# A change to a kernel

A Trainium2 kernel in raw Bass. Each change is traced through the code before it is run; then its result is given, and at the end why.

## The inputs

From the reference program:

~~~python
kernel_name = 'mk_sandwich_d1_jaxref_r2_9c4913'
~~~

The reference program's inputs, by name, type and shape:

~~~text
L0_attn_x: float32 [4, 2048, 512]
L0_attn_Wq: float32 [512, 512]
L0_attn_Wk: float32 [512, 512]
L0_attn_Wv: float32 [512, 512]
L0_attn_Wg: float32 [512, 512]
L0_attn_Wb: float32 [512, 512]
L0_attn_Wa: float32 [16, 512]
L0_attn_dt_bias: float32 [16]
L0_attn_A_log: float32 [16]
L0_attn_norm_w: float32 [32]
L0_attn_Wo: float32 [512, 512]
L0_attn_bo: float32 [512]
L0_ffn_col_emb: float32 [16, 512]
L0_ffn_gate_w1: float32 [512, 256]
L0_ffn_gate_b1: float32 [256]
L0_ffn_gate_w2: float32 [256, 16]
L0_ffn_gate_b2: float32 [16]
L0_ffn_W_cols: float32 [16, 512, 128]
L0_ffn_b_cols: float32 [16, 128]
L0_ffn_proj_w: float32 [2048, 512]
L0_ffn_proj_b: float32 [512]
L0_ffn_ln_g: float32 [512]
L0_ffn_ln_b: float32 [512]
~~~

## The kernel

This version passes the check below. Parts that the changes do not touch are left out, as marked.

~~~python
import math
from collections import Counter
from contextlib import ExitStack
import concourse.bass as bass
from concourse import mybir
F32 = mybir.dt.float32
I32 = mybir.dt.int32
U32 = mybir.dt.uint32
ALU = mybir.AluOpType
ACT = mybir.ActivationFunctionType
AX = mybir.AxisListType
B, L, D = 4, 2048, 512
H, DH = 16, 32
P = 128
KD = D // P
HP = P // DH
T = 64
NT = L // T
BL = P // T
TB = B // BL
BT = B * T
C = DH
NC = T // C
CS = C // 2
ROWGAP = 16
G = KD * B
NP = 5
E, N = 16, 128
HID = 256
ROWS = B * L
XSW = D + 4
SHARE = ROWS + 2 * P
PADROW = E // 2 * SHARE
# ... lines 34 to 38 left out
NEG = -1.0e30
WID = [CS - 1 - s for s in range(CS - 1)]
GU = G // 2
NW = 3
PAIRS_IN = 16 * HP
# ... lines 44 to 57 stand in the diff
        self.eng, self.sem, self.s, self.sent, self.n = eng, sem, s, sent, 0
    def __call__(self, ins, signal=None, behind=0, hold=False):
# ... lines 60 to 67 left out
        if behind is not None:
            self.eng.wait_ge(self.sem, self.n - behind)
    def hold(self, signal, behind=0):
        self.eng.wait_ge(self.s[signal], self.sent[signal] - behind)
def sandwich_kernel(nc, x, w_in, wa, dt_bias, a_log, norm_w, wo, bo, col_emb, gw1, gb1, gw2, gb2,
                    w_cols, b_cols, proj_w, proj_b, ln_g, ln_b,
                    c_sq, c_sel, c_mask, c_iota, c_pad, c_tok, c_row, c_col, out, xs_dram):
    with ExitStack() as ctx:
        def sb(name, shape, dt=F32):
            return ctx.enter_context(nc.sbuf_tensor(name, shape, dt))
        def ps(name, shape):
            return ctx.enter_context(nc.psum_tensor(name, shape, F32))
        def sem(name):
            return ctx.enter_context(nc.semaphore(name))
        squares = sb("squares", [P, 5, P])
        ident, blk1, ucum, ustrict, ones = (squares[:, i, :] for i in range(5))
        mask = sb("mask", [P, C])
        iota = sb("iota", [P, E])
        w_sb = sb("w_sb", [P, KD, NP * D])
        wa_sb = sb("wa_sb", [P, KD, H])
        dtb = sb("dtb", [P, H])
        neg_a = sb("neg_a", [P, H])
        nw = sb("nw", [P, 1])
# ... lines 91 to 93 left out
        bo_sb = sb("bo_sb", [P, D])
# ... lines 95 to 100 left out
        eps6 = sb("eps6", [P, 1])
        lnq = sb("lnq", [P, 1])
# ... lines 103 to 109 stand in the diff
        xT = sb("xT", [P, KD, BT])
        stats = sb("stats", [P, TB, 6])
        x_mv, y_mv, x1_mv = (sb(f"{n}_mv", [P, TB, 2]) for n in ("x", "y", "x1"))
        x_rn, y_rn, x1_rn = (sb(f"{n}_rn", [P, 2, TB]) for n in ("x", "y", "x1"))
# ... lines 114 to 116 left out
        alog = sb("alog", [P, 4, TB * H])
        la = sb("la", [P, TB, H])
# ... lines 119 to 128 stand in the diff
        silu = [sb(f"silu{p}", [P, G, T]) for p in range(2)]
        Ak = [sb(f"Ak{c}", [P, 2, G, CS]) for c in range(NC)]
        Aq = [sb(f"Aq{c}", [P, G, C]) for c in range(NC)]
        kqd = [sb(f"kqd{c}", [P, G, 2, C]) for c in range(NC)]
        kd = [sb(f"kd{c}", [P, G, C]) for c in range(NC)]
        delT = [sb(f"delT{c}", [P, G, C]) for c in range(NC)]
# ... lines 135 to 137 left out
        S = sb("S", [P, G, DH])
        Sd = sb("Sd", [P, G, DH])
        Ut = sb("Ut", [P, G, CS])
        oT = sb("oT", [P, G, T])
        ctxT = sb("ctxT", [P, G, T])
# ... lines 143 to 145 left out
        xfT = sb("xfT", [P, KD, BT])
        hT = [pairs[n][:, CS - 1].rearrange("p g t -> p (g t)") for n in range(HID // P)]
        lt = sb("lt", [P, 6, TB, E])
# ... lines 149 to 154 left out
        slotf = sb("slotf", [P, TB])
# ... lines 156 to 163 stand in the diff
        ce = qsq[0][0:E, :]
        tabf = kqd[0][:].rearrange("p g a t -> p (g a t)")[:, 0:6 * P].rearrange("p (n m) -> p n m", n=6)
# ... lines 166 to 188 left out
        at = 0
# ... lines 190 to 196 left out
        tb = in_qr(3, E)
# ... lines 198 to 208 left out
        kkq = ps("kkq", [P, G, 2, C])
        uk = ps("uk", [P, G, C])
        uq = ps("uq", [P, G, C])
        su = ps("su", [P, G, DH])
# ... lines 213 to 217 left out
        dve_step, act_step, pool_step = sem("dve_step"), sem("act_step"), sem("pool_step")
        names = """x_loaded xres_loaded x1_ready store_done
# ... lines 220 to 226 stand in the diff
            xf_ready xfT_full xfT_ready c_ready hid_full h_ready logits_full logits_read lg_ready sig_ready d_ready e_ready
# ... lines 228 to 235 left out
        def take(eng, name, n=1, free=0, use=""):
            seen[eng, name, use] += n
            if seen[eng, name, use] > free:
                eng.wait_ge(s[name], seen[eng, name, use] - free)
        def bank(*use):
            return work[BANK[use]][:]
        def unit(a, hp):
            return a[:, hp * GU:(hp + 1) * GU]
        def flat(a):
            return a.rearrange("p g t -> p (g t)")
        def per_chunk(a):
            return a.rearrange("p (g c t) -> p g c t", g=GU, c=NC)
        pair_rows = nc.dram_tensor("pair_rows", (NC, 2, HP, C, G * CS + ROWGAP), F32, kind="Internal").ap()
        block = ctx.enter_context(nc.Block())
# ... lines 250 to 265 left out
        def _(sp):
            for dst, src in loads:
                sp.dma_start(dst, src).then_inc(loaded, 16)
            def load_tokens(i):
                take(sp, "eg_ready", 2, free=2)
                for bl in range(BL):
                    sp.dma_start(xt[bl * T:(bl + 1) * T], x_v[bl, bass.ds(i, 1)].rearrange("i t b d -> (i t) b d"))\
                        .then_inc(s["x_loaded"], 16)
# ... lines 274 to 299 left out
            def store(i):
                take(sp, "x1_ready", TB)
                for bl in range(BL):
                    sp.dma_start(out_v[bl, bass.ds(i, 1)].rearrange("i t b d -> (i t) b d"), x1[bl * T:(bl + 1) * T])\
                        .then_inc(s["store_done"], 16)
            def step(chain, after, ahead, block, following):
                if chain:
                    fetch_pairs(0, 1)
                if after:
                    load_residual(block)
# ... lines 310 to 322 stand in the diff
                step(1 <= b <= NT, 2 <= b <= NT + 1, b < NT, b - 2, min(b + 1, NT - 1))
                if b == NT:
                    for read in ("q_sq_ready", "v_read", "beta_ready", "gate_used"):
                        sp.wait_ge(s[read], (4 if read == "q_sq_ready" else 2) * NT)
                    for dst, src in ((pad, c_pad), (lg_sb, ln_g.partition_broadcast(P)), (lb_sb, ln_b.partition_broadcast(P))):
                        sp.dma_start(dst, src).then_inc(s["m_pad"], 16)
# ... lines 329 to 345 left out
            for e in range(E):
                behind = nc.sync.value_load(cnt[0:1, e:e + 1], min_val=0, max_val=PADROW)
                sp.dma_start(xs_dram[bass.ds(behind, P)], pad).then_inc(s["m_pad"], 16)
# ... lines 349 to 357 left out
        def _(pe):
            holder, uses = {}, Counter()
            def into(*use):
                before = holder.get(BANK[use])
                if before:
                    pe.wait_ge(s[before[0]], before[1])
# ... lines 364 to 369 stand in the diff
                hg = 2 * hp + half
                for f in range(KD):
                    mm = pe.matmul(w[:, half * BT:(half + 1) * BT], w_sb[:, f, j * D + hg * P:j * D + (hg + 1) * P],
                                   xT[:, f, :], start=(f == 0), stop=(f == KD - 1))
                if half:
                    mm.then_inc(s[name + "_full"], 1)
            def squares_sum(n):
                take(pe, "q_sq_ready")
                w = into("ss", n)
                pe.matmul(w, blk1, qsq[n % 2][:], start=True, stop=True).then_inc(s["ss_full"], 1)
            def turn(name, src, n):
                w = into(name, n)
                for half in range(2):
                    f = 2 * n + half
# ... lines 384 to 431 stand in the diff
            def decays(hp):
# ... lines 433 to 439 left out
                mm.then_inc(s["G_full"], 1)
            def outputs_squares_sum(hp):
                take(pe, "o_sq_ready")
                w = into("rms", hp)
                pe.matmul(w, blk1, osq[hp], start=True, stop=True).then_inc(s["rms_full"], 1)
            def output_projection(tb):
                w = into("wo", tb)
                for hg in range(KD):
                    mm = pe.matmul(w, flat(ctxT[:, hg * B + tb * BL:hg * B + (tb + 1) * BL, :]), wo_sb[:, hg, :],
                                   start=(hg == 0), stop=(hg == KD - 1))
                mm.then_inc(s["wo_full"], 1)
# ... lines 451 to 457 left out
            def gate_logits(tb):
# ... lines 459 to 468 left out
                if tb == TB - 1:
                    mm.then_inc(s["logits_full"], 1)
            def ranks():
# ... lines 472 to 478 left out
                for tb in range(TB):
                    mm = pe.matmul(w[:, TB * E:(TB + 1) * E], ones, ohs[:, tb, :], start=False, stop=(tb == TB - 1),
                                   skip_group_check=True)
# ... lines 482 to 601 stand in the diff
            pe.sem_inc(s["ce_n"], -1)
            for k in range(KD):
                mm = pe.transpose(work[0][:, k * E:(k + 1) * E], ce[:, k * P:(k + 1) * P], ident[0:E, 0:E])
            for k in range(KD):
                mm = pe.transpose(work[0][:, KD * E + k:KD * E + k + 1], pb_sb[0:1, k * P:(k + 1) * P], ident[0:1, 0:1])
            mm.then_inc(s["ce_T"], 1)
            for b in range(NT + 3):
                step((b + 1) % 2, 1 <= b <= NT, 2 <= b <= NT + 1, b < NT, b >= 3)
            def turn_rows(m):
# ... lines 611 to 615 left out
                mm.then_inc(s["m_t"], 1)
            def neurons(m):
# ... lines 618 to 622 left out
                mm.then_inc(s["m_h"], 1)
# ... lines 624 to 639 left out
        def _(act):
# ... lines 641 to 646 stand in the diff
                                              scale=rn[:, 0, tb:tb + 1], bias=rn[:, 1, tb:tb + 1]), ready)
# ... lines 648 to 664 left out
            def length_of_normed(mv, rn):
# ... lines 666 to 673 left out
                act.sem_inc(s["c_ready"], 1)
            def copy_outputs(c):
                take(act, "o_full")
                link(nc.scalar.activation(oT[:, :, c * C:(c + 1) * C], uq[:], ACT.Copy), "uq_free", hold=True)
            def copy_turned(name, dst, n):
# ... lines 679 to 690 stand in the diff
                    .then_inc(s["q_r_ready"], 1)
# ... lines 692 to 698 stand in the diff
                take(act, "diff_ready")
                link(nc.scalar.activation(flat(unit(dec, hp)), flat(unit(dec, hp)), ACT.Exp), "dec_ready")
# ... lines 701 to 730 stand in the diff
                if ahead:
                    take(act, "alpha_read")
# ... lines 733 to 790 stand in the diff
            act.sem_inc(s["setup_v"], -1)
# ... lines 792 to 832 left out
        def _(pool):
            link = Chain(pool, pool_step, s, sent)
            def decay_state(p, c):
                take(pool, "S_ready")
                nc.gpsimd.tensor_tensor(Sd[:], S[:], eg_end[p][:, :, c:c + 1].to_broadcast([P, G, DH]), ALU.mult)\
                    .then_inc(s["Sd_ready"], 1)
# ... lines 839 to 846 stand in the diff
                        a = pairs[j][:, t0, :, t0 + 1:CS]
                        t = c * C + j * CS + t0 + 1
                        ins = nc.gpsimd.tensor_tensor(a, a, beta[:, :, t:t + WID[t0]], ALU.mult)
                    ins.then_inc(s["pr_ready"], 1)
            def step(p, chain, after, ahead, late, added):
# ... lines 852 to 859 left out
                if ahead:
                    take(pool, "la_ready")
                    nc.gpsimd.tensor_copy(lax, la[:].unsqueeze(3).to_broadcast([P, TB, H, DH])).then_inc(s["lax_ready"], 1)
                if after:
                    for hp in range(2):
                        take(pool, "ctx_raw")
                        nc.gpsimd.tensor_tensor(unit(ctxT, hp), unit(ctxT, hp), unit(silu[1 - p], hp), ALU.mult)\
# ... lines 867 to 872 stand in the diff
                    for tb in range(TB):
# ... lines 874 to 890 stand in the diff
                    take(pool, "xres_loaded", 16 * BL)
                    for tb in range(TB):
# ... lines 893 to 900 stand in the diff
                    decay_k_and_q(0)
# ... lines 902 to 948 left out
        def _(dve):
# ... lines 950 to 960 left out
            def token_stats(src, mv, tb, ready):
                link(v.bn_stats(stats[:, tb, :], src[:, tb, :]))
                link(v.bn_aggr(mv[:, tb, :], stats[:, tb, :]), ready if tb == TB - 1 else None)
# ... lines 964 to 967 left out
            def decay_products(c):
                take(dve, "kkq_full")
                d = dec[:, :, c * C:(c + 1) * C]
                link(v.tensor_tensor(Ak[c][:].rearrange("p j g t -> p g j t"),
# ... lines 972 to 992 stand in the diff
                link(v.transpose(delT[c][:], uk[:]), "delT_ready")
            def add_to_state():
                take(dve, "su_full")
                take(dve, "Sd_ready")
                link(v.tensor_tensor(S[:], Sd[:], su[:], ALU.add), "S_ready")
# ... lines 998 to 1008 stand in the diff
                link(v.scalar_tensor_tensor(alog[:, 1, :], alog[:, 0, :], 0.0, alog[:, 3, :], ALU.max, ALU.add))
                link(v.tensor_tensor(la[:], alog[:, 1, :].rearrange("p (b h) -> p b h", b=TB),
# ... lines 1011 to 1017 stand in the diff
                link(v.tensor_tensor(lt[:, 1], lw[:, :, 1, :], gb2_sb[:].unsqueeze(1).to_broadcast([P, TB, E]), ALU.add))
                link(v.tensor_scalar(lt[:, 1], lt[:, 1], -87.5, None, ALU.max), "lg_ready")
                link(v.tensor_tensor(lt[:, 0], lw[:, :, 0, :], c_rstd[:].unsqueeze(2).to_broadcast([P, TB, E]), ALU.mult), "logits_read")
# ... lines 1021 to 1036 left out
            def rows_of_tokens():
# ... lines 1038 to 1041 left out
                link(v.tensor_tensor(rows[:], rows[:], w[:, TB * E:(TB + 1) * E], ALU.add), "rank_read")
                link(v.tensor_tensor(lt[:, 5], lt[:, 5], oh[:], ALU.mult))
# ... lines 1044 to 1061 stand in the diff
                    log_alpha()
                if after:
                    normed_outputs(1)
# ... lines 1065 to 1119 stand in the diff
            link(v.memset(tiny[:], 1e-24))
# ... lines 1121 to 1207 left out
    behind = np.where(e % 2, first + 1 - P, first)
# ... lines 1209 to 1216 left out
    mask = np.where(np.arange(C)[None, :] >= (p % DH)[:, None], 0.0, NEG)
# ... lines 1218 to 1248 left out
~~~

## The check

Each version is built for the chip and then run in the instruction-level simulator with its race detector on. The run must end, and the outputs must be finite and agree with the reference within bounds. A version can fail by a data race, a semaphore race, a deadlock, NaN or inf, wrong values, a read of memory that it has not written, or a refusal by the build. The simulator fills memory that was never written with NaN and refuses most reads of bytes that still belong to an earlier tile.

## Change 1, to the kernel above

~~~diff
--- before.py
+++ after.py
@@ -44,14 +44,14 @@
 PARTS = (0, (CS - 1) // 2, CS - 1)
 OUTSTANDING = 2
 TURNS = [
-    ("logits",), ("xT", 0), ("xT", 1), ("qk", 0), ("rms", 0), ("rms", 1), ("alpha",), ("qk", 1), ("ss", 0),
-    ("qk", 2), ("wo", 0), ("wo", 1), ("rank",), ("ss", 1), ("G", 0), ("G", 1), ("qk", 3), ("ss", 2),
-    ("gate", 0), ("ss", 3), ("gate", 1), ("beta", 0), ("beta", 1), ("xfT", 0), ("xfT", 1), ("v", 0), ("v", 1),
-    ("hid",),
+    ("xT", 0), ("xT", 1), ("logits",), ("rms", 0), ("rms", 1), ("qk", 0), ("qk", 1), ("ss", 0), ("qk", 2), ("ss", 1),
+    ("G", 0), ("G", 1), ("wo", 0), ("rank",), ("wo", 1), ("ss", 2), ("qk", 3), ("ss", 3), ("gate", 0), ("gate", 1),
+    ("beta", 0), ("beta", 1), ("xfT", 0), ("xfT", 1), ("hid",), ("v", 0), ("v", 1),
 ]
 BANK = {use: n % NW for n, use in enumerate(TURNS)}
+BANK["alpha",] = BANK["logits",]
 READ_BY = dict(xT="xT_ready", qk="q_sq_ready", ss="ss_read", alpha="alpha_read", rms="rms_read", G="eg_ready", wo="wo_read",
-               rank="rank_read", gate="gate_used", beta="beta_ready", v="v_read", xfT="xfT_ready", hid="h_ready",
+               rank="rank_read", gate="gate_used", beta="beta_read", v="v_read", xfT="xfT_ready", hid="h_ready",
                logits="logits_read")
 class Chain:
     def __init__(self, eng, sem, s, sent):
@@ -103,7 +103,7 @@
         eps5 = sb("eps5", [P, 1])
         three_halves = sb("three_halves", [P, 1])
         tiny, minus_tiny = sb("tiny", [P, 1]), sb("minus_tiny", [P, 1])
-        minus_half = sb("minus_half", [P, 1])
+        minus_half, half = sb("minus_half", [P, 1]), sb("half", [P, 1])
         bc = sb("bc", [P, E])
         xt = sb("xt", [P, TB, D])
         xn = sb("xn", [P, TB, D])
@@ -119,10 +119,9 @@
         eg = sb("eg", [P, G, T])
         eg_end = [sb(f"eg_end{p}", [P, G, NC]) for p in range(2)]
         dec = sb("dec", [P, G, T])
-        qraw = [sb(f"qraw{n}", [P, GU * T]) for n in range(2)]
         qsq = [sb(f"qsq{n}", [P, GU * T]) for n in range(2)]
-        qr = [sb(f"qr{n}", [P, GU * T]) for n in range(2)]
-        sg = sb("sg", [P, GU * T])
+        qr = [sb(f"qr{n}", [P, GU * T]) for n in range(4)]
+        gT0 = sb("gT0", [P, GU * T])
         kq = sb("kq", [P, G, NC, 2, C])
         vT = sb("vT", [P, G, T])
         beta = sb("beta", [P, G, T])
@@ -156,8 +155,7 @@
         slot = sb("slot", [P, TB], I32)
         tok0 = sb("tok0", [P, TB])
         ctx_flat = ctxT[:].rearrange("p g t -> p (g t)")
-        gsb = qsq[1][:], ctx_flat[:, 0:GU * T]
-        gT = qraw[1][:], ctx_flat[:, GU * T:2 * GU * T]
+        gT = gT0[:], qsq[1][:]
         lax = xt[:].rearrange("p b (h e) -> p b h e", h=H)
         junk = y
         osq = [y[:, hp, :] for hp in range(2)]
@@ -220,7 +218,7 @@
             x_mv_ready y_mv_ready x1_mv_ready xn_ready xT_full xT_ready alpha_full alpha_read la_l_ready la_ready lax_ready
             G_full g_copied gT_ready diff_ready dec_ready eg_ready
             qk_full q_sq_ready ss_full ss_read q_r_ready kq_ready
-            v_full beta_full gate_full v_read beta_ready vb_free gate_ready gate_used
+            v_full beta_full gate_full v_read beta_read beta_ready vb_free gate_ready gate_used
             pr_ready Ak_ready kkq_full A_ready kt_ready kd_ready kqd_ready
             uk_full uq_free corr_full delT_ready S_ready su_full Sd_ready o_full
             o_sq_ready rms_full rms_read o_r_ready ctx_raw ctx_ready wo_full wo_read zn_ready
@@ -310,13 +308,14 @@
                 if chain:
                     write_rows(1)
                     fetch_pairs(1, 0)
+                if ahead:
+                    load_tokens(following)
+                if chain:
                     fetch_pairs(1, 1)
-                if ahead:
-                    load_tokens(following)
+                if after:
+                    store(block)
+                if ahead:
                     write_rows(0)
-                if after:
-                    store(block)
-                if ahead:
                     fetch_pairs(0, 0)
             load_tokens(0)
             for b in range(NT + 3):
@@ -364,6 +363,10 @@
                 uses[use[0]] += HID // P if use[0] == "hid" else 1
                 holder[BANK[use]] = READ_BY[use[0]], uses[use[0]]
                 return bank(*use)
+            def beside(*use):
+                uses[use[0]] += 1
+                holder[BANK[use]] = READ_BY[use[0]], uses[use[0]]
+                return bank(*use)
             def project(name, j, hp, half):
                 use = (name, hp if name != "qk" else 2 * j + hp)
                 w = bank(*use) if half else into(*use)
@@ -384,48 +387,46 @@
                     for tb in range(TB):
                         mm = pe.transpose(w[:, half * BT + tb * P:half * BT + (tb + 1) * P], src[:, tb, f * P:(f + 1) * P], ident)
                 mm.then_inc(s[name + "_full"], 1)
-            def on_tiles(half, full, product):
-                for g in range(half * GU, (half + 1) * GU):
+            def on_tiles(product):
+                for g in range(G):
                     for h in range(HP):
                         mm = product(g, slice(DH * h, DH * h + DH), slice(DH * h, DH * h + CS))
-                if half and full:
-                    mm.then_inc(s[full], 1)
-            def key_products(c, half):
-                if not half:
-                    take(pe, "A_ready", free=1, use="kkq")
-                on_tiles(half, "kkq_full", lambda g, q, q_half: pe.matmul(
-                    kkq[q, g], kq[q, g, c, 0, :], kq[q, g, c].rearrange("p a t -> p (a t)"), start=True, stop=True))
-            def state_to_u(c, half):
-                if not half:
-                    take(pe, "kqd_ready")
-                    take(pe, "S_ready")
-                on_tiles(half, "uk_full", lambda g, q, q_half: pe.matmul(
-                    uk[q, g], S[q, g, :], kqd[c][q, g, 0, :], start=(g == 0), stop=True, skip_group_check=True))
-            def first_half_to_u(c, half):
-                if not half:
-                    take(pe, "A_ready")
-                    take(pe, "delT_ready")
-                on_tiles(half, "corr_full", lambda g, q, q_half: pe.matmul(
+                return mm
+            def key_products(c):
+                take(pe, "A_ready", free=1, use="kkq")
+                on_tiles(lambda g, q, q_half: pe.matmul(
+                    kkq[q, g], kq[q, g, c, 0, :], kq[q, g, c].rearrange("p a t -> p (a t)"), start=True, stop=True))\
+                    .then_inc(s["kkq_full"], 1)
+            def state_to_u(c):
+                take(pe, "kqd_ready")
+                take(pe, "S_ready")
+                on_tiles(lambda g, q, q_half: pe.matmul(
+                    uk[q, g], S[q, g, :], kqd[c][q, g, 0, :], start=(g == 0), stop=True, skip_group_check=True))\
+                    .then_inc(s["uk_full"], 1)
+            def first_half_to_u(c):
+                take(pe, "A_ready")
+                take(pe, "delT_ready")
+                on_tiles(lambda g, q, q_half: pe.matmul(
                     uk[q, g, CS:C], delT[c][q_half, g, :], Ak[c][q_half, 1, g, :],
-                    start=False, stop=True, skip_group_check=True))
-            def state_to_outputs(c, half):
-                if not half:
-                    take(pe, "uq_free", free=1)
-                on_tiles(half, None, lambda g, q, q_half: pe.matmul(
+                    start=False, stop=True, skip_group_check=True)).then_inc(s["corr_full"], 1)
+            def state_to_outputs(c):
+                take(pe, "uq_free", free=1)
+                on_tiles(lambda g, q, q_half: pe.matmul(
                     uq[q, g], S[q, g, :], kqd[c][q, g, 1, :], start=(g == 0), stop=True, skip_group_check=True))
-            def chunk_to_outputs(c, half):
-                on_tiles(half, "o_full", lambda g, q, q_half: pe.matmul(
-                    uq[q, g], delT[c][q, g, :], Aq[c][q, g, :], start=False, stop=True, skip_group_check=True))
-            def change_state(c, half):
-                if not half:
-                    take(pe, "delT_ready")
-                    take(pe, "kd_ready")
-                on_tiles(half, "su_full", lambda g, q, q_half: pe.matmul(
-                    su[q, g, :], kd[c][q, g, :], delT[c][q, g, :], start=True, stop=True))
-            def log_alpha(tb):
-                w = bank("alpha") if tb else into("alpha")
+            def chunk_to_outputs(c):
+                on_tiles(lambda g, q, q_half: pe.matmul(
+                    uq[q, g], delT[c][q, g, :], Aq[c][q, g, :], start=False, stop=True, skip_group_check=True))\
+                    .then_inc(s["o_full"], 1)
+            def change_state(c):
+                take(pe, "delT_ready")
+                take(pe, "kd_ready")
+                on_tiles(lambda g, q, q_half: pe.matmul(
+                    su[q, g, :], kd[c][q, g, :], delT[c][q, g, :], start=True, stop=True)).then_inc(s["su_full"], 1)
+            def log_alpha(tb, late):
+                w = bank("alpha") if tb else beside("alpha") if late else into("alpha")
+                at = 2 * TB * E + tb * H
                 for f in range(KD):
-                    mm = pe.matmul(w[:, tb * H:(tb + 1) * H], xT[:, f, tb * P:(tb + 1) * P], wa_sb[:, f, :],
+                    mm = pe.matmul(w[:, at:at + H], xT[:, f, tb * P:(tb + 1) * P], wa_sb[:, f, :],
                                    start=(f == 0), stop=(f == KD - 1))
                 if tb == TB - 1:
                     mm.then_inc(s["alpha_full"], 1)
@@ -482,120 +483,82 @@
                 mm.then_inc(s["rank_full"], 1)
             def step(p, chain, after, ahead, late):
                 if chain:
-                    state_to_u(0, 0)
-                if late:
-                    gate_logits(0)
-                if chain:
-                    state_to_u(0, 1)
-                if late:
-                    gate_logits(1)
+                    state_to_u(0)
+                    state_to_outputs(0)
+                    key_products(1)
                 if ahead:
                     take(pe, "xn_ready", TB)
                     turn("xT", xn, 0)
                     turn("xT", xn, 1)
-                if after:
-                    chunk_to_outputs(NC - 1, 0)
-                    chunk_to_outputs(NC - 1, 1)
+                if late:
+                    gate_logits(0)
+                    gate_logits(1)
+                if after:
+                    outputs_squares_sum(0)
+                    outputs_squares_sum(1)
                 if ahead:
                     take(pe, "xT_ready", 2)
+                    log_alpha(0, late)
+                    log_alpha(1, late)
                     project("qk", 0, 0, 0)
                     project("qk", 0, 0, 1)
-                if chain:
-                    key_products(1, 0)
-                    key_products(1, 1)
-                if after:
-                    outputs_squares_sum(0)
-                    outputs_squares_sum(1)
-                if ahead:
-                    log_alpha(0)
-                if chain:
-                    first_half_to_u(0, 0)
-                if ahead:
-                    log_alpha(1)
                     project("qk", 0, 1, 0)
+                if chain:
+                    first_half_to_u(0)
+                if ahead:
+                    project("qk", 0, 1, 1)
                     squares_sum(0)
-                if chain:
-                    first_half_to_u(0, 1)
-                if ahead:
-                    project("qk", 0, 1, 1)
                     project("qk", 1, 0, 0)
-                if chain:
-                    state_to_outputs(0, 0)
-                if after:
-                    take(pe, "ctx_ready", 2)
-                    output_projection(0)
-                if chain:
-                    state_to_outputs(0, 1)
-                if ahead:
                     project("qk", 1, 0, 1)
-                if chain:
-                    change_state(0, 0)
-                if after:
-                    output_projection(1)
-                if chain:
-                    change_state(0, 1)
-                if late:
-                    ranks()
-                if ahead:
                     squares_sum(1)
                     take(pe, "lax_ready")
                     decays(0)
                     decays(1)
-                if chain:
-                    state_to_u(1, 0)
-                if ahead:
+                if after:
+                    take(pe, "ctx_ready", 2)
+                    output_projection(0)
+                if chain:
+                    change_state(0)
+                    chunk_to_outputs(0)
+                if late:
+                    ranks()
+                if after:
+                    output_projection(1)
+                if chain:
+                    state_to_u(1)
+                    state_to_outputs(1)
+                if ahead:
+                    squares_sum(2)
                     project("qk", 1, 1, 0)
-                if chain:
-                    state_to_u(1, 1)
-                if ahead:
                     project("qk", 1, 1, 1)
-                    squares_sum(2)
+                    squares_sum(3)
                     project("gate", 4, 0, 0)
-                if chain:
-                    chunk_to_outputs(0, 0)
-                if ahead:
-                    squares_sum(3)
                     project("gate", 4, 0, 1)
-                if chain:
-                    chunk_to_outputs(0, 1)
-                if ahead:
                     project("gate", 4, 1, 0)
                     project("gate", 4, 1, 1)
+                if chain:
+                    first_half_to_u(1)
+                if ahead:
                     take(pe, "kq_ready", 4)
-                    key_products(0, 0)
+                    key_products(0)
                     project("beta", 3, 0, 0)
-                    key_products(0, 1)
                     project("beta", 3, 0, 1)
-                if chain:
-                    first_half_to_u(1, 0)
-                if ahead:
                     project("beta", 3, 1, 0)
-                if chain:
-                    first_half_to_u(1, 1)
+                    project("beta", 3, 1, 1)
                 if after:
                     take(pe, "xf_ready", TB)
                     turn("xfT", xfw, 0)
-                if ahead:
-                    project("beta", 3, 1, 1)
-                if chain:
-                    state_to_outputs(1, 0)
-                if after:
                     turn("xfT", xfw, 1)
-                if ahead:
-                    project("v", 2, 0, 0)
-                if chain:
-                    state_to_outputs(1, 1)
-                if ahead:
-                    project("v", 2, 0, 1)
-                    project("v", 2, 1, 0)
-                if chain:
-                    change_state(1, 0)
-                if after:
                     take(pe, "xfT_ready", 2)
                     gate_hidden()
-                if chain:
-                    change_state(1, 1)
-                if ahead:
+                if ahead:
+                    project("v", 2, 0, 0)
+                    project("v", 2, 0, 1)
+                if chain:
+                    change_state(1)
+                    chunk_to_outputs(1)
+                if ahead:
+                    project("v", 2, 1, 0)
                     project("v", 2, 1, 1)
             pe.wait_ge(loaded, ALL)
             pe.wait_ge(s["ce_n"], 1)
@@ -641,6 +604,8 @@
             link = Chain(act, act_step, s, sent)
             def load_ln_exp():
                 nc.scalar.preload_act_table_set("natural_log_exp_and_others")
+            def load_tanh_gelu():
+                nc.scalar.preload_act_table_set("gelu_and_others")
             def norm_tokens(dst, src, rn, ready):
                 for tb in range(TB):
                     link(nc.scalar.activation(dst[:, tb, 0:D], src[:, tb, :], ACT.Identity,
@@ -679,12 +644,12 @@
                 take(act, name + "_full")
                 link(nc.scalar.activation(dst[:, 2 * n:2 * n + 2, :].rearrange("p k t -> p (k t)"), bank(name, n), ACT.Copy), name + "_ready")
             def copy_and_square(n):
-                take(act, "kq_ready", free=2)
+                j, hp = divmod(n, 2)
                 take(act, "qk_full")
-                nc.scalar.activation(qraw[n % 2][:], bank("qk", n), ACT.Copy)
+                nc.scalar.activation(unit(kq, hp)[:, :, :, 1 - j, :], per_chunk(bank("qk", n)), ACT.Copy)
                 link(nc.scalar.activation(qsq[n % 2][:], bank("qk", n), ACT.Square), "q_sq_ready")
             def inverse_norm(n):
-                r = qr[n % 2][:]
+                r = qr[n][:]
                 take(act, "ss_full")
                 link(nc.scalar.activation(r, bank("ss", n), ACT.Ln), "ss_read", hold=True)
                 nc.scalar.activation(r, r, ACT.Exp, scale=-0.5, **({"bias": lnq[:]} if n < 2 else {}))\
@@ -692,7 +657,7 @@
             def copy_decays(hp, p_next):
                 take(act, "G_full")
                 w = bank("G", hp)
-                link(nc.scalar.activation(gsb[hp], w, ACT.Copy), "g_copied")
+                link(nc.scalar.activation(flat(unit(dec, hp)), w, ACT.Copy), "g_copied")
                 nc.scalar.activation(unit(eg_end[p_next], hp), per_chunk(w)[:, :, :, C - 1], ACT.Exp)
                 link(nc.scalar.activation(flat(unit(eg, hp)), w, ACT.Exp), "eg_ready")
             def pair_decays(hp):
@@ -701,30 +666,30 @@
             def square_outputs(hp):
                 nc.scalar.activation(osq[hp], flat(unit(oT, hp)), ACT.Square).then_inc(s["o_sq_ready"], 1)
             def inverse_rms(hp):
-                r = qr[hp][:]
+                r = qr[2 + hp][:]
                 take(act, "rms_full")
                 link(nc.scalar.activation(r, bank("rms", hp), ACT.Ln, scale=1.0 / DH, bias=eps6[:]), "rms_read", hold=True)
                 nc.scalar.activation(r, r, ACT.Exp, scale=-0.5).then_inc(s["o_r_ready"], 1)
-            def sigmoid(name, hp, dst):
-                take(act, name + "_full")
-                return nc.scalar.activation(dst, bank(name, hp), ACT.Sigmoid)
+            def gate_tanh(p, hp):
+                take(act, "gate_full")
+                link(nc.scalar.activation(flat(unit(silu[1 - p], hp)), bank("gate", hp), ACT.Tanh, scale=0.5), "gate_ready")
+            def beta_sigmoid(hp):
+                b = flat(unit(beta, hp))
+                take(act, "beta_full")
+                link(nc.scalar.activation(b, bank("beta", hp), ACT.Tanh, scale=0.5), "beta_read", hold=True)
+                link(nc.scalar.activation(b, b, ACT.Identity, scale=0.5, bias=half[:]), "beta_ready")
             def copy_values(hp):
                 take(act, "v_full")
                 link(nc.scalar.activation(flat(unit(vT, hp)), bank("v", hp), ACT.Copy), "v_read")
             def step(p, chain, after, ahead, late):
                 if ahead:
                     norm_tokens(xn, xt, x_rn, "xn_ready")
+                if after:
+                    square_outputs(0)
+                    square_outputs(1)
+                if ahead:
                     copy_turned("xT", xT, 0)
                     copy_turned("xT", xT, 1)
-                if late:
-                    take(act, "lg_ready")
-                    nc.scalar.activation(lt[:, 1], lt[:, 1], ACT.Exp, scale=-1.0).then_inc(s["sig_ready"], 1)
-                if after:
-                    copy_outputs(NC - 1)
-                    square_outputs(0)
-                    square_outputs(1)
-                if ahead:
-                    copy_and_square(0)
                 if after:
                     inverse_rms(0)
                     inverse_rms(1)
@@ -733,58 +698,67 @@
                     link(nc.scalar.activation(alog[:, 2, :], alog[:, 0, :], ACT.Abs))
                     link(nc.scalar.activation(alog[:, 2, :], alog[:, 2, :], ACT.Exp, scale=-1.0))
                     nc.scalar.activation(alog[:, 3, :], alog[:, 2, :], ACT.Ln, bias=1.0).then_inc(s["la_l_ready"], 1)
-                if after:
-                    take(act, "ctx_raw", 2)
-                if ahead:
+                    take(act, "kt_ready", 2, free=2)
+                    take(act, "kqd_ready", 2, free=2)
+                    copy_and_square(0)
+                if late:
+                    take(act, "lg_ready")
+                    nc.scalar.activation(lt[:, 1], lt[:, 1], ACT.Exp, scale=-1.0).then_inc(s["sig_ready"], 1)
+                if ahead:
+                    copy_and_square(1)
                     inverse_norm(0)
-                    copy_and_square(1)
                     copy_and_square(2)
+                    inverse_norm(1)
+                    take(act, "kd_ready", 2, free=2)
+                    copy_decays(0, 1 - p)
+                    copy_decays(1, 1 - p)
                 if late:
                     take(act, "d_ready")
                     nc.scalar.activation(lt[:, 3], lt[:, 2], ACT.Exp).then_inc(s["e_ready"], 1)
-                if ahead:
-                    inverse_norm(1)
-                    copy_decays(0, 1 - p)
-                    copy_decays(1, 1 - p)
+                if after:
+                    take(act, "ctx_raw", 2)
+                if chain:
+                    copy_outputs(0)
                 if after:
                     take(act, "y_mv_ready")
                     token_norm(y_rn, y_mv)
                     norm_tokens(y, y, y_rn, "zn_ready")
                 if ahead:
                     pair_decays(0)
-                    copy_and_square(3)
                     pair_decays(1)
                     inverse_norm(2)
+                    copy_and_square(3)
                     inverse_norm(3)
-                    take(act, "gate_used", free=1)
-                    link(sigmoid("gate", 0, sg[:]), "gate_ready")
-                    take(act, "gate_used", free=1)
-                    link(sigmoid("gate", 1, sg[:]), "gate_ready")
                 if after:
                     take(act, "x1_mv_ready")
                     token_norm(x1_rn, x1_mv)
                     norm_tokens(xfw, x1, x1_rn, "xf_ready")
-                    length_of_normed(x1_mv, x1_rn)
-                if chain:
-                    copy_outputs(0)
-                if after:
-                    copy_turned("xfT", xfT, 0)
-                if ahead:
+                load_tanh_gelu()
+                if ahead:
+                    gate_tanh(p, 0)
+                    gate_tanh(p, 1)
                     if chain:
                         take(act, "vb_free")
-                    link(sigmoid("beta", 0, flat(unit(beta, 0))), "beta_ready")
-                    link(sigmoid("beta", 1, flat(unit(beta, 1))), "beta_ready")
-                    copy_values(0)
-                if after:
+                        take(act, "pr_ready", 8)
+                    beta_sigmoid(0)
+                    beta_sigmoid(1)
+                if after:
+                    copy_turned("xfT", xfT, 0)
                     copy_turned("xfT", xfT, 1)
                     take(act, "hid_full")
                     for n in range(HID // P):
                         link(nc.scalar.activation(hT[n], bank("hid")[:, n * BT:(n + 1) * BT], ACT.Gelu, bias=gb1_sb[:, n:n + 1]), "h_ready")
+                if ahead:
+                    copy_values(0)
                 load_ln_exp()
-                if ahead:
-                    copy_values(1)
+                if chain:
+                    copy_outputs(1)
+                if ahead:
                     take(act, "x_mv_ready")
                     token_norm(x_rn, x_mv)
+                    copy_values(1)
+                if after:
+                    length_of_normed(x1_mv, x1_rn)
             act.wait_ge(loaded, ALL)
             load_ln_exp()
             act.wait_ge(s["setup_v"], 1)
@@ -839,8 +813,8 @@
             def decay_k_and_q(c):
                 link(nc.gpsimd.tensor_tensor(kqd[c][:], kq[:, :, c], eg[:, :, c * C:(c + 1) * C].unsqueeze(2).to_broadcast([P, G, 2, C]),
                                              ALU.mult), "kqd_ready")
-            def pairs_times_beta(c, j):
-                for n in range(2):
+            def pairs_times_beta(c, j, parts=(0, 1)):
+                for n in parts:
                     take(pool, f"pairs_in{j}{n}0", PAIRS_IN // 2)
                     take(pool, f"pairs_in{j}{n}1", PAIRS_IN // 2)
                     for t0 in range(PARTS[n], PARTS[n + 1]):
@@ -867,6 +841,14 @@
                             .then_inc(s["ctx_ready"], 1)
                 if chain:
                     pairs_times_beta(1, 0)
+                if ahead:
+                    for hp in range(2):
+                        take(pool, "gT_ready")
+                        d = flat(unit(dec, hp))
+                        link(nc.gpsimd.tensor_tensor(d, d, gT[hp], ALU.subtract))
+                        by_chunk = d.rearrange("p (n t) -> p n t", t=C)
+                        link(nc.gpsimd.tensor_tensor(by_chunk, by_chunk, mask[:].unsqueeze(1).to_broadcast([P, GU * NC, C]), ALU.add),
+                             "diff_ready")
                 if late:
                     take(pool, "slot_ready")
                     link(nc.gpsimd.tensor_tensor(xfw[:, :, 0:D], xfw[:, :, 0:D], pb_sb[:].unsqueeze(1).to_broadcast([P, TB, D]), ALU.add))
@@ -874,17 +856,9 @@
                         nc.gpsimd.indirect_dma_start(
                             xs_dram, bass.IndirectOffsetOnAxis(ap=slot[:, tb:tb + 1].bitcast(U32), axis=0),
                             xfw[:, tb, :], None).then_inc(s["scat_done"], 16)
-                if ahead:
-                    take(pool, "gT_ready")
-                    d0 = flat(unit(dec, 0))
-                    link(nc.gpsimd.tensor_tensor(d0, gsb[0], gT[0], ALU.subtract))
-                    n0 = d0.rearrange("p (n t) -> p n t", t=C)
-                    link(nc.gpsimd.tensor_tensor(n0, n0, mask[:].unsqueeze(1).to_broadcast([P, GU * NC, C]), ALU.add), "diff_ready")
-                    take(pool, "gT_ready")
-                    d1 = flat(unit(dec, 1))
-                    link(nc.gpsimd.tensor_tensor(d1, gsb[1], gT[1], ALU.subtract))
-                    n1 = d1.rearrange("p (n t) -> p n t", t=C)
-                    link(nc.gpsimd.tensor_tensor(n1, n1, mask[:].unsqueeze(1).to_broadcast([P, GU * NC, C]), ALU.add), "diff_ready")
+                if chain:
+                    decay_state(p, 1)
+                    pairs_times_beta(1, 1, (0,))
                 if late:
                     pool.wait_ge(s["scat_done"], added)
                 if after:
@@ -893,8 +867,7 @@
                         take(pool, "zn_ready")
                         link(nc.gpsimd.tensor_tensor(x1[:, tb, :], x1[:, tb, :], y[:, tb, :], ALU.add), "x1_ready")
                 if chain:
-                    decay_state(p, 1)
-                    pairs_times_beta(1, 1)
+                    pairs_times_beta(1, 1, (1,))
                 if ahead:
                     take(pool, "eg_ready", 2)
                     take(pool, "kq_ready", 4)
@@ -972,21 +945,24 @@
                                      kkq[:, :, 0, :].rearrange("p g (j t) -> p g j t", j=2),
                                      d.rearrange("p g (j t) -> p g j t", j=2), ALU.mult), "Ak_ready")
                 link(v.tensor_tensor(Aq[c][:], kkq[:, :, 1, :], d, ALU.mult), "A_ready")
-            def solve_half(c, j):
+            def solve_half(c, j, between=None):
                 h = slice(j * CS, (j + 1) * CS)
                 th = slice(c * C + j * CS, c * C + (j + 1) * CS)
                 for g in turns:
                     link(v.tensor_tensor(uk[:, g, h], vT[:, g, th], uk[:, g, h], ALU.subtract), behind=1)
-                for g in turns:
-                    link(v.tensor_tensor(uk[:, g, h], uk[:, g, h], beta[:, g, th], ALU.mult), behind=1)
+                for i, g in enumerate(turns):
+                    link(v.tensor_tensor(uk[:, g, h], uk[:, g, h], beta[:, g, th], ALU.mult),
+                         "vb_free" if i and (c, j) == (NC - 1, 1) else None, behind=1, hold=True)
                 for t0 in range(CS - 1):
+                    if between and t0 == PARTS[1]:
+                        between()
                     if t0 in PARTS:
                         take(dve, "pr_ready")
                     n, at = WID[t0], j * CS + t0
                     pr = pairs[j][:, t0, :, t0 + 1:CS]
                     for i, g in enumerate(turns):
                         link(v.tensor_tensor(Ut[:, g, 0:n], pr[:, g], uk[:, g, at:at + 1].to_broadcast([P, G // 2, n]), ALU.mult),
-                             "vb_free" if i and (c, j, t0) == (NC - 1, 1, PARTS[1]) else None, behind=1, hold=True)
+                             behind=1)
                     for i, g in enumerate(turns):
                         link(v.tensor_tensor(uk[:, g, at + 1:at + 1 + n], uk[:, g, at + 1:at + 1 + n], Ut[:, g, 0:n],
                                              ALU.subtract), f"pairs_free{j}" if i and t0 == CS - 2 else None, behind=1, hold=True)
@@ -998,11 +974,11 @@
             def scale(n):
                 j, hp = divmod(n, 2)
                 take(dve, "q_r_ready")
-                link(v.tensor_tensor(unit(kq, hp)[:, :, :, 1 - j, :], per_chunk(qraw[n % 2][:]), per_chunk(qr[n % 2][:]), ALU.mult), "kq_ready", hold=(n == 1))
+                link(v.tensor_tensor(unit(kq, hp)[:, :, :, 1 - j, :], unit(kq, hp)[:, :, :, 1 - j, :], per_chunk(qr[n][:]), ALU.mult), "kq_ready")
             def alpha_argument():
                 take(dve, "alpha_full")
                 link(v.tensor_tensor(alog[:, 0, :].rearrange("p (b h) -> p b h", b=TB),
-                                     bank("alpha")[:, 0:TB * H].rearrange("p (b h) -> p b h", b=TB),
+                                     bank("alpha")[:, 2 * TB * E:2 * TB * E + TB * H].rearrange("p (b h) -> p b h", b=TB),
                                      dtb[:].unsqueeze(1).to_broadcast([P, TB, H]), ALU.add), "alpha_read", hold=True)
             def log_alpha():
                 take(dve, "la_l_ready")
@@ -1011,7 +987,15 @@
                                      neg_a[:].unsqueeze(1).to_broadcast([P, TB, H]), ALU.mult), "la_ready")
             def normed_outputs(hp):
                 take(dve, "o_r_ready")
-                link(v.scalar_tensor_tensor(flat(unit(ctxT, hp)), flat(unit(oT, hp)), nw[:], qr[hp][:], ALU.mult, ALU.mult), "ctx_raw")
+                link(v.scalar_tensor_tensor(flat(unit(ctxT, hp)), flat(unit(oT, hp)), nw[:], qr[2 + hp][:], ALU.mult, ALU.mult), "ctx_raw")
+            def output_rows(tb):
+                take(dve, "wo_full")
+                link(v.tensor_tensor(y[:, tb, :], bank("wo", tb), bo_sb[:], ALU.add), "wo_read", hold=True)
+                token_stats(y, y_mv, tb, "y_mv_ready")
+            def gate_values(p, hp):
+                half_silu = flat(unit(silu[1 - p], hp))
+                take(dve, "gate_ready")
+                link(v.scalar_tensor_tensor(half_silu, half_silu, 1.0, bank("gate", hp), ALU.add, ALU.mult), "gate_used")
             def logits_of_columns():
                 take(dve, "logits_full")
                 lw = bank("logits")[:, 0:2 * TB * E].rearrange("p (b a e) -> p b a e", b=TB, a=2)
@@ -1044,18 +1028,19 @@
                 link(v.tensor_reduce(slotf[:], lt[:, 5], AX.X, ALU.add))
                 link(v.tensor_copy(slot[:], slotf[:]), "slot_ready")
             def step(p, chain, after, ahead, late):
-                if late:
-                    take(dve, "c_ready")
-                    logits_of_columns()
                 if chain:
                     take(dve, "v_read", 2)
                     take(dve, "uk_full")
                     solve_half(0, 0)
                     decay_products(1)
+                if late:
+                    take(dve, "c_ready")
+                    logits_of_columns()
+                if ahead:
+                    alpha_argument()
+                if chain:
                     for c in range(NC):
                         link(v.transpose(kd[c][:], kq[:, :, c, 0, :]), "kt_ready")
-                if ahead:
-                    alpha_argument()
                 if after:
                     normed_outputs(0)
                 if ahead:
@@ -1065,55 +1050,53 @@
                 if chain:
                     take(dve, "corr_full")
                     solve_half(0, 1)
+                if ahead:
+                    scale(0)
                 if late:
                     choose_columns()
-                if ahead:
-                    take(dve, "kqd_ready", 2, free=2)
-                    scale(0)
-                if after:
-                    take(dve, "wo_full")
-                    link(v.tensor_tensor(y[:, 0, :], bank("wo", 0), bo_sb[:], ALU.add), "wo_read", hold=True)
-                    token_stats(y, y_mv, 0, "y_mv_ready")
+                if after:
+                    output_rows(0)
+                if chain:
+                    add_to_state()
+                if ahead:
+                    for hp in range(2):
+                        take(dve, "g_copied")
+                        link(v.transpose(gT[hp], flat(unit(dec, hp))), "gT_ready")
                 if late:
                     weigh_columns()
-                if after:
-                    take(dve, "wo_full")
-                    link(v.tensor_tensor(y[:, 1, :], bank("wo", 1), bo_sb[:], ALU.add), "wo_read", hold=True)
-                    token_stats(y, y_mv, 1, "y_mv_ready")
-                if late:
                     rows_of_tokens()
-                if chain:
-                    add_to_state()
+                if after:
+                    output_rows(1)
                 if ahead:
                     scale(1)
-                    take(dve, "g_copied")
-                    link(v.transpose(gT[0], gsb[0]), "gT_ready")
-                    take(dve, "g_copied")
-                    link(v.transpose(gT[1], gsb[1]), "gT_ready")
                 if chain:
                     take(dve, "uk_full")
                     solve_half(1, 0)
                 if ahead:
                     scale(2)
                     scale(3)
-                    take(dve, "gate_ready")
-                    link(v.tensor_tensor(flat(unit(silu[1 - p], 0)), bank("gate", 0), sg[:], ALU.mult), "gate_used")
                 if after:
                     for tb in range(TB):
                         take(dve, "x1_ready")
                         token_stats(x1, x1_mv, tb, "x1_mv_ready")
                 if ahead:
                     take(dve, "dec_ready", 2)
+                if chain:
+                    take(dve, "corr_full")
+                    solve_half(1, 1, (lambda: decay_products(0)) if ahead else None)
+                elif ahead:
                     decay_products(0)
-                    take(dve, "gate_ready")
-                    link(v.tensor_tensor(flat(unit(silu[1 - p], 1)), bank("gate", 1), sg[:], ALU.mult), "gate_used")
+                if ahead:
+                    gate_values(p, 0)
+                    gate_values(p, 1)
+                if chain:
+                    add_to_state()
+                if ahead:
                     next_tokens_stats()
-                if chain:
-                    take(dve, "corr_full")
-                    solve_half(1, 1)
-                    add_to_state()
             dve.wait_ge(loaded, ALL)
             link(v.memset(eps6[:], 1e-6))
+            link(v.memset(half[:], 0.5))
+            link(v.tensor_scalar(nw[:], nw[:], 0.5, None, ALU.mult))
             link(v.memset(lnq[:], -0.5 * math.log(DH)))
             link(v.memset(eps5[:], 1e-5))
             link(v.memset(three_halves[:], 1.5))
~~~

### Trace

1. The diff in order.
- TURNS is reordered; BANK gives "alpha" the bank of "logits"; `READ_BY` for beta becomes `beta_read`.
- A `half` buffer is added. `qraw` and `sg` go, `qr` grows to four, `gT0` is new, and `gT[1]` is `qsq[1]`; `gsb` becomes `dec`.
- SP reorders load_tokens, fetch_pairs(1, 1), store and write_rows(0).
- PE gains `beside`, loses the split halves, moves alpha to columns from `2*TB*E`, and gets a new step order.
- ACT writes raw q/k into `kq`, uses Tanh for gate and beta, adds waits on kt, kqd, kd and pr, and is reordered.
- Pool splits `pairs_times_beta(1, 1)` and moves the decay differences.
- DVE scales `kq` in place, adds `gate_values` and `output_rows`, moves `vb_free`, puts `decay_products(0)` inside the last solve, and halves `nw`.

2. Bank table, n % 3. Bank 0: xT0, rms0, qk1, ss1, wo0, ss2, gate0, beta1, hid. Bank 1: xT1, rms1, ss0, G0, rank, qk3, gate1, xfT0, v0. Bank 2: logits, qk0, qk2, G1, wo1, ss3, beta0, xfT1, v1. Alpha joins bank 2 between logits and qk0. The PE calls follow that order, so each `into` waits for the previous holder's reader, alpha excepted; that is taken up in step 8.

3. Is raw `kq` overwritten while the old block still needs it? At b=1 ACT waits kt_ready >= 2 and kqd_ready >= 2 (seen 4, free 2), so the transposes and both decays are done. PE's `key_products(1)` precedes qk0, and the Trainium skill's TensorE page has matmuls completing in program order, so `qk_full` covers its reads. DVE's `scale(n)` waits the (n+1)th `q_r_ready`, raised after ACT's copy and chained square. These accesses are ordered.

4. `dec` and `gT`. ACT's `copy_decays` overwrites `dec`, which `decay_products(1)` reads in the same step. `G_full` follows `lax_ready`, which follows `la_ready`, which DVE raises after `decay_products(1)`; kd_ready covers the kd readers. `gT[1] = qsq[1]` is written after the second `g_copied`, which follows `inverse_norm(1)` and hence `ss_full` 2, so PE has read it. `copy_and_square(3)` rewrites it after `pair_decays(1)` took `diff_ready`. Each handoff has its wait.

5. `qr[2]` and `qr[3]` serve both rms and ss. `inverse_norm(2)` comes after `take(act, "ctx_raw", 2)`, so DVE has read the rms value. Next step's `inverse_rms(0)` follows `rms_full`, which PE raises after the previous `take(pe, "kq_ready", 4)`. `silu[1 - p]` is written after `gate_full`, itself after PE's ctx_ready wait, so Pool has read the old contents. The factor: (tanh(g/2)+1)·g is 2·silu, and `nw` times 0.5 restores it; beta = 0.5·tanh+0.5 with `half` memset to 0.5 in setup. The values agree.

6. Does the new order deadlock? beta1 (bank 0) waits gate_used 1, after `solve_half(1, 1)` on DVE. That solve needs corr_full and kkq_full, both issued by PE before beta, and pr_ready from Pool. Pool's last part follows x1_ready, which needs zn_ready, earlier on ACT. SP issues fetch_pairs(1, 1) before `store`, so Pool's first part can finish before x1. `load_tokens` waits eg_ready, which needs nothing fetched later. ACT's take of pr_ready 8 matches three calls of 2 parts and two of 1 part; vb_free is raised before gate_values. hid (bank 0) waits beta_read 2, reachable once gate_used 1 lets beta1 through. No cycle appears.

7. vT and beta reuse. `vb_free` now sits on the last beta multiply of (1, 1), after both vT subtractions, with `hold=True`; ACT also waits for Pool's eight products before writing beta. `chunk_to_outputs(1)` follows `change_state(1)`, which took delT_ready, and A_ready was taken by `first_half_to_u(1)`. uq has its uq_free count. In-place `uk` updates are separated from PE writes by uk_full, corr_full, delT_ready and S_ready.

8. Alpha in bank 2. `beside` increments uses and replaces the holder, with no `wait_ge`. At a middle trip, say b=3, late, chain, after and ahead all hold. PE issues: gate_logits(0), gate_logits(1) with `logits_full`; squares sums; `take(pe, "xT_ready", 2)`; then `log_alpha(0, late)` through `beside`. TB=2, E=16: logits occupy columns 0 to 63; alpha begins at 64 and ends at 95. Both lie in the one 2 KiB bank, across all 128 partitions.

9. Do the bytes overlap? No: 0:64 against 64:96. The logits group has finished, so alpha's start flag clears bits without destroying logits data. The later qk0 does wait: its holder is alpha_read, raised by `alpha_argument`, which DVE issues after `logits_of_columns`. So the values survive and later holders are safe.

10. Is DVE's logits read ordered before the alpha matmuls? DVE waits uk_full, solves (0, 0), forms decay_products(1), then takes c_ready and logits_full and reads `lw[:, :, 1, :]` and `lw[:, :, 0, :]`, finally raising `logits_read`. PE's waits between gate_logits(1) and log_alpha are o_sq_ready (ACT, at step start), the rms bank waits on xT_ready, and xT_ready 2. ACT raises all of these from xn and xT copies, before it takes lg_ready. None follows DVE's logits reads. So nothing puts `logits_read` before alpha's first matmul, and nothing puts alpha's completion before the logits read either, since `alpha_full` is taken only in `alpha_argument`, afterwards.

11. What does that mean for the memory? The Trainium skill's PSUM page says TensorE writing and VectorE reading one bank and quadrant at once collide even at disjoint columns, and that guarding must be by bank and quadrant. Here bank 2, all four quadrants, has an unordered PE write beside a DVE read in every step from b=3 to NT-1. The previous `into("alpha")` carried the wait that this version leaves out.

12. Weighing. Buffers, counts and queue orders traced elsewhere close, and no certain hang or wrong value was found. The fault left is the unordered same-bank pair of `log_alpha` and `logits_of_columns`. Disjoint bytes leave some chance that it goes unreported, but the forecast is a PSUM bank conflict between them.

Verdict before the run: it fails with a data race (chance of passing: 36 in 100).

### Result

The version failed with a data race.

~~~text
PsumBankConflict: PSUM bank conflict (core 0): DVE READ(work2) and the earlier PE WRITE(work2) both use PSUM bank 2, partitions 0-31, and nothing orders them: the earlier instruction is PE instruction #2179 and engine DVE is only synchronized with PE instructions through #2170.
Prior Instruction I-6279 :  PE Matmult out=[dt.float32@work2_set+80:[[512, 128], [1, 16]]] in=[dt.float32@wa_sb_set+32:[[64, 128], [1, 16]], dt.float32@xT_set+640:[[1024, 128], [1, 128]]] start_tensor_calc=False stop_tensor_calc=False tile_size=(128, 128) tile_position=(0, 0) 
Current Instruction I-52342 : DVE TensorTensor wait:S[logits_full]>=1 out=[dt.float32@lt_set+32:[[192, 128], [1, 32]]] in=[dt.float32@work2_set+16:[[512, 128], [32, 2], [1, 16]], dt.float32@gb2_sb_set:[[16, 128], [0, 2], [1, 16]]] op=AluOpType.add  update:S[dve_step]++1
~~~

## Trying a fix

Step 10 found this fault. PE Matmult I-6279 writes `work2_set+80`: 64 + 16, so tb=1 of `log_alpha`. DVE I-52342, the first read in `logits_of_columns`, waits only for `logits_full`. PSUM bank 2 needs the `logits_read` wait that `beside` omits; `into("alpha")` supplies it and keeps the shared bank.

~~~diff
--- before.py
+++ after.py
@@ -424,5 +424,5 @@
                     su[q, g, :], kd[c][q, g, :], delT[c][q, g, :], start=True, stop=True)).then_inc(s["su_full"], 1)
             def log_alpha(tb, late):
-                w = bank("alpha") if tb else beside("alpha") if late else into("alpha")
+                w = bank("alpha") if tb else into("alpha")
                 at = 2 * TB * E + tb * H
                 for f in range(KD):
~~~

The first alpha matmul now waits for `logits_read`, the last DVE read of the logits, and qk0 still waits for `alpha_read`. DVE reaches `logits_read` with only earlier PE work: `state_to_u(0)`, `key_products(1)` and `gate_logits`, so no cycle should arise. The call of `into` in the left-out part of `gate_logits` is likely but unseen, and another race in the large reordering may have been hidden by this one. Chance of passing: 73 in 100.

The patched version passed the check.

The run confirms that this one wait orders the pair; the patched version was not run on a chip. It cures the fault. It gives up the overlap that `beside` sought: in a late trip PE holds alpha until DVE has done `solve_half(0, 0)`, `decay_products(1)` and its logits reads. The qk work behind it was held past those reads before the patch too, through `alpha_read`. `beside` and the `late` argument of `log_alpha` stay unused. DVE could instead wait for `alpha_full` before the logits reads, with qk0 still held for `alpha_read`, which DVE raises after them. The `into` in `gate_logits` stands in left-out lines; the pass supports it, since the patch adds a wait for `logits_read` only if the logits are the recorded holder of bank 2.

## Why change 1 failed

The deciding rule is the Trainium skill's PSUM page: two different engines may not touch one bank and quadrant together, even at disjoint columns.

Before the change, `into("qk", 0)` carried the wait for `logits_read`, and alpha followed qk0 in the same bank 0, so it came after the logits reads as well. By that page a chip is exposed to `PSUM_COLLISION` and wrong data whenever the two accesses overlap; not run.

The trace in hindsight. The forecast was right, by the right cause. Steps 8 to 10 decided it.

Step 11 is false in "The previous `into("alpha")` carried the wait that this version leaves out". In the old TURNS logits, qk0 and alpha all fall in bank 0 (indices 0, 3, 6), so `into("alpha")` waited on `q_sq_ready`. Step 10 also misstates a source: ACT raises `o_sq_ready` from `square_outputs`, which squares `oT`, and not from the xn or xT copies; it is still raised before ACT takes `lg_ready`, so the conclusion stands.

The result settles step 12's doubt whether disjoint bytes would go unreported. It does not test the other closures; the patched version, which keeps those lines, shows that the check accepts them.

To carry over. When two PSUM uses are packed into disjoint columns of one bank and the bank's wait is bypassed, check that the accesses of any two different engines to it, here the second use's TensorE write and the VectorE read of the first, are ordered by bank and quadrant. In a case like this one, either the writer waits for the reader, or the reader first waits for both writes.
